# Attention layer in raw Bass: the software pipeline deepened by one step, with per-engine order, PSUM turn order and buffer lookahead rearranged

A Trainium2 kernel in raw Bass, reviewed for correctness before it was run.

## The reference

~~~python
import numpy as np
import jax
import jax.numpy as jnp
def _softmax(x, axis=-1):
    return jax.nn.softmax(x, axis=axis)
def _gelu(x):
    return jax.nn.gelu(x, approximate=True)
def _silu(x):
    return jax.nn.silu(x)
def _sigmoid(x):
    return jax.nn.sigmoid(x)
def _layernorm(x, axis=-1, eps=1e-05):
    m = jnp.mean(x, axis=axis, keepdims=True)
    v = jnp.var(x, axis=axis, keepdims=True)
    return (x - m) / jnp.sqrt(v + eps)
def _scatter_add(tgt, idx, src, axis=0):
    return tgt.at[idx].add(src)
def _segment_sum(src, seg, n):
    return jax.ops.segment_sum(src, seg, n)
kernel_name = 'mk_adj_preln_d1_adj_r2_10f0ae'
def setup_inputs(seed: int=0):
    np.random.seed(seed)
    _w = jnp.asarray
    def _rec_inputs():
        import jax
        import jax.numpy as jnp
        _gk = jax.random.key(seed)
        x = -0.0001538 + 1 * jax.random.normal(jax.random.fold_in(_gk, 1), (128, 128, 384), jnp.float32)
        _w = (1.0 + jnp.arange(128, dtype=jnp.float32)) ** (-0.5)
        _w = _w / _w.mean()
        _pij = jnp.clip(0.125 * _w[:, None] * _w[None, :], 0.0, 1.0)
        _a = jax.random.uniform(jax.random.fold_in(_gk, 2), (128, 128, 128)) < _pij
        _a = jnp.logical_or(_a, jnp.swapaxes(_a, -1, -2))
        _a = jnp.logical_or(_a, jnp.eye(128, dtype=bool))
        _af = _a.astype(jnp.float32)
        _af = _af * jax.random.uniform(jax.random.fold_in(_gk, 3), (128, 128, 128), jnp.float32, 0.05, 4.42607)
        adj = _af
        return (x, adj)
    x, adj = _rec_inputs()
    def _L0_gnn_setup():
        import jax, jax.numpy as jnp
        import numpy as np
        NUM_HEADS = 12
        HIDDEN = 384
        HEAD = HIDDEN // NUM_HEADS
        SCALE = HIDDEN ** (-0.5)
        key = jax.random.key(seed)
        ks = jax.random.split(key, 8)
        B, N = (16, 256)
        std = HIDDEN ** (-0.5)
        return {'x': jax.random.normal(ks[0], (B, N, HIDDEN), dtype=jnp.float32), 'encoding_bias': jax.random.normal(ks[1], (B, N, N), dtype=jnp.float32), 'Wq': jax.random.normal(ks[2], (HIDDEN, HIDDEN), dtype=jnp.float32) * std, 'Wk': jax.random.normal(ks[3], (HIDDEN, HIDDEN), dtype=jnp.float32) * std, 'Wv': jax.random.normal(ks[4], (HIDDEN, HIDDEN), dtype=jnp.float32) * std, 'bv': jax.random.normal(ks[5], (HIDDEN,), dtype=jnp.float32) * 0.01, 'Wo': jax.random.normal(ks[6], (HIDDEN, HIDDEN), dtype=jnp.float32) * std, 'bo': jax.random.normal(ks[7], (HIDDEN,), dtype=jnp.float32) * 0.01}
    _L0_gnn_all = _L0_gnn_setup()
    _L0_gnn_in = {k: v for k, v in _L0_gnn_all.items() if k in ('Wq', 'Wk', 'Wv', 'bv', 'Wo', 'bo')}
    del _L0_gnn_all
    return {'x': x, 'adj': adj, 'L0_gnn_Wq': _L0_gnn_in['Wq'], 'L0_gnn_Wk': _L0_gnn_in['Wk'], 'L0_gnn_Wv': _L0_gnn_in['Wv'], 'L0_gnn_bv': _L0_gnn_in['bv'], 'L0_gnn_Wo': _L0_gnn_in['Wo'], 'L0_gnn_bo': _L0_gnn_in['bo']}
def reference(x, adj, L0_gnn_Wq, L0_gnn_Wk, L0_gnn_Wv, L0_gnn_bv, L0_gnn_Wo, L0_gnn_bo):
    import jax
    import jax.numpy as jnp
    def _L0_gnn_ref(x, encoding_bias, Wq, Wk, Wv, bv, Wo, bo):
        import jax, jax.numpy as jnp
        import numpy as np
        NUM_HEADS = 12
        HIDDEN = 384
        HEAD = HIDDEN // NUM_HEADS
        SCALE = HIDDEN ** (-0.5)
        B, N, _ = x.shape
        q = (x @ Wq.T).reshape(B, N, NUM_HEADS, HEAD)
        k = (x @ Wk.T).reshape(B, N, NUM_HEADS, HEAD)
        v = (x @ Wv.T + bv).reshape(B, N, NUM_HEADS, HEAD)
        a = jnp.einsum('bnhd,bmhd->bhnm', q, k) * SCALE + encoding_bias[:, None, :, :]
        pad_mask = jnp.all(a == 0, axis=-1)
        a = jnp.where(pad_mask[..., None], -jnp.inf, a)
        a = jax.nn.softmax(a, axis=-1)
        a = jnp.nan_to_num(a)
        o = jnp.einsum('bhnm,bmhd->bnhd', a, v).reshape(B, N, HIDDEN)
        return o @ Wo.T + bo
    h = jnp.maximum(_layernorm(x, axis=-1), 0.0)
    x = x + _L0_gnn_ref(h, adj, L0_gnn_Wq, L0_gnn_Wk, L0_gnn_Wv, L0_gnn_bv, L0_gnn_Wo, L0_gnn_bo)
    return x
_drawn_inputs = setup_inputs
def setup_inputs(seed=0):
    import zlib
    import numpy as np
    out = dict(_drawn_inputs(seed))
    spreads = {}
    factors = {'L0_gnn_Wq': 3.928, 'L0_gnn_Wk': 3.898, 'L0_gnn_bv': 5.599, 'L0_gnn_bo': 6.18}
    for name, (base, spread) in spreads.items():
        noise = np.random.default_rng([zlib.crc32(name.encode()), seed]).standard_normal(out[name].shape)
        drawn = base * np.exp(spread * noise) if base else spread * noise
        out[name] = jnp.asarray(drawn.astype(out[name].dtype))
    for name, factor in factors.items():
        out[name] = (out[name] * factor).astype(out[name].dtype)
    return out
~~~

## The kernel before

This version passed the check below.

~~~python
from contextlib import ExitStack
import concourse.bass as bass
from concourse import mybir
F32 = mybir.dt.float32
F32R = mybir.dt.float32r
ALU = mybir.AluOpType
ACT = mybir.ActivationFunctionType
AX_X = mybir.AxisListType.X
HEADS = 12
GROUP = 2
SLOTS = 2 * GROUP
EPS = 1e-5
DMA = 16
TURNS = [(r, name) for r, names in enumerate([
    ["h_t0", "h_t1", "o", "v0", "qk0", "qk1", "qk2", "av"],
    ["o", "v1", "qk3", "qk4", "qk5", "av"],
]) for name in names]
def turn(step, name):
    return step // GROUP * len(TURNS) + TURNS.index((step % GROUP, name))
def group_of(step):
    return step - step % GROUP
def attention_layer(nc, x, adj, wq_t, wk_t, wv_t, wo_t, bv, bo, out):
    graphs, nodes, width = x.shape
    head = width // HEADS
    tiles = width // 128
    quads = 128 // head
    scale = float(width) ** -0.5
    bodies = graphs // SLOTS
    qk_tiles = 2 * tiles
    def count(body, graph, each=1, more=0):
        return body * (SLOTS * each) + (graph * each + more)
    def there(body, graph):
        return not isinstance(body, int) or 0 <= SLOTS * body + graph < graphs
    def wait(eng, semaphore, value):
        if not isinstance(value, int) or value > 0:
            eng.wait_ge(semaphore, value)
    def run(eng, step, ahead, peeled=1):
        last = bodies - 1 - -(-ahead // SLOTS)
        for s in range(-ahead, peeled * SLOTS):
            step(max(s // SLOTS, 0), s - max(s // SLOTS, 0) * SLOTS)
        with eng.Fori(peeled, last + 1) as body:
            for s in range(SLOTS):
                step(body, s)
        for s in range((last + 1) * SLOTS, graphs + 2):
            step(s // SLOTS, s % SLOTS)
    with ExitStack() as ctx:
        def sb(name, shape, dtype=F32):
            return ctx.enter_context(nc.sbuf_tensor(name, [128, *shape], dtype))
        def sem(name):
            return ctx.enter_context(nc.semaphore(name))
        identity = sb("identity", [128])
        minus_half = sb("minus_half", [1])
        minus_one = sb("minus_one", [1])
        eps_column = sb("eps_column", [1])
        bv_rows = sb("bv_rows", [width])
        bo_rows = sb("bo_rows", [width])
        w_names = ["q", "k", "v", "o"]
        w_full = {n: sb(f"w_{n}", [tiles, width]) for n in w_names}
        w_hi = {n: sb(f"w_{n}_hi", [tiles, width], F32R) for n in w_names}
        w_lo = {n: sb(f"w_{n}_lo", [tiles, width], F32R) for n in w_names}
        x_in = sb("x_in", [SLOTS, width])
        x_bo = sb("x_bo", [SLOTS, width])
        adj_in = sb("adj_in", [SLOTS, nodes])
        out_rows = sb("out_rows", [SLOTS, width])
        bn_parts = sb("bn_parts", [SLOTS, 6])
        mean_var = sb("mean_var", [SLOTS, 2])
        var_eps = sb("var_eps", [SLOTS, 1])
        minus_mean = sb("minus_mean", [SLOTS, 1])
        rstd = sb("rstd", [SLOTS, 1])
        h_rows = sb("h_rows", [GROUP, width])
        h_hi = sb("h_hi", [tiles, GROUP, nodes], F32R)
        h_lo = sb("h_lo", [tiles, GROUP, nodes], F32R)
        qk_t = sb("qk_t", [2, qk_tiles, GROUP, nodes])
        v_rows = sb("v_rows", [SLOTS, width])
        scores = sb("scores", [2, tiles, quads, nodes])
        minus_max = sb("minus_max", [2, HEADS])
        max_abs = sb("max_abs", [2, HEADS])
        probs = sb("probs", [2, HEADS, nodes])
        sums = sb("sums", [2, HEADS])
        inverse = sb("inverse", [2, HEADS])
        factor = sb("factor", [2, HEADS])
        attn = sb("attn", [2, HEADS, nodes])
        attn_t = sb("attn_t", [2, HEADS, nodes])
        o_hi = sb("o_hi", [2, tiles, nodes], F32R)
        o_lo = sb("o_lo", [2, tiles, nodes], F32R)
        ps_scores = [ctx.enter_context(nc.psum_tensor(f"ps_scores{j}", [128, 512], F32))
                     for j in range(quads)]
        ps_attn = [ctx.enter_context(nc.psum_tensor(f"ps_attn{n}", [128, 512], F32)) for n in range(2)]
        ps_turn = [ctx.enter_context(nc.psum_tensor(f"ps_turn{n}", [128, 512], F32)) for n in range(2)]
        s_weights = sem("s_weights")
        s_biases = sem("s_biases")
        s_x = [sem(f"s_x{s}") for s in range(SLOTS)]
        s_adj = [sem(f"s_adj{s}") for s in range(SLOTS)]
        s_stored = [sem(f"s_stored{s}") for s in range(SLOTS)]
        s_blank = sem("s_blank")
        s_constants = sem("s_constants")
        s_small = sem("s_small")
        s_h = sem("s_h")
        s_x_bo = sem("s_x_bo")
        s_attn = sem("s_attn")
        s_h_t = sem("s_h_t")
        s_qk = sem("s_qk")
        s_v = sem("s_v")
        s_scores = sem("s_scores")
        s_attn_t = sem("s_attn_t")
        s_av = sem("s_av")
        s_o = sem("s_o")
        s_h_hi = sem("s_h_hi")
        s_qk_out = sem("s_qk_out")
        s_exp = sem("s_exp")
        s_attn_t_out = sem("s_attn_t_out")
        s_o_hi = sem("s_o_hi")
        s_w_hi = sem("s_w_hi")
        s_w_lo = sem("s_w_lo")
        s_parts = sem("s_parts")
        s_stats = sem("s_stats")
        s_h_lo = sem("s_h_lo")
        s_v_out = sem("s_v_out")
        s_biased = sem("s_biased")
        s_max = sem("s_max")
        s_abs = sem("s_abs")
        s_inverse = sem("s_inverse")
        s_factor = sem("s_factor")
        s_o_lo = sem("s_o_lo")
        s_out = sem("s_out")
        block = ctx.enter_context(nc.Block())
        def rows(dram, body, graph):
            return dram[bass.ds(body * SLOTS + graph, 1), :, :].rearrange("g n d -> n (g d)")
        @block.sync
        def _(sp):
            def load_x(body, graph):
                wait(sp, s_x_bo, count(body, graph - SLOTS, 1, 1))
                slot = graph % SLOTS
                sp.dma_start(x_in[:, slot, :], rows(x, body, graph)).then_inc(s_x[slot], DMA)
            def load_adj(body, graph):
                wait(sp, s_biased, count(body, graph - SLOTS + 1, quads))
                slot = graph % SLOTS
                sp.dma_start(adj_in[:, slot, :], rows(adj, body, graph)).then_inc(s_adj[slot], DMA)
            def step(body, s):
                if there(body, s + 3):
                    load_adj(body, s + 3)
                if there(body, s - 2):
                    slot = (s - 2) % SLOTS
                    sp.wait_ge(s_out, count(body, s - 2, 1, 1))
                    sp.dma_start(rows(out, body, s - 2), out_rows[:, slot, :]).then_inc(s_stored[slot], DMA)
                if there(body, s + GROUP) and there(body, s + SLOTS + GROUP):
                    load_x(body, s + SLOTS + GROUP)
            for g in range(SLOTS):
                load_x(0, g)
            for n, w in zip(w_names, [wq_t, wk_t, wv_t, wo_t]):
                sp.dma_start(w_full[n][:], w.rearrange("(t p) n -> p t n", p=128)).then_inc(s_weights, DMA)
            sp.dma_start(bo_rows[:], bo.partition_broadcast(128)).then_inc(s_biases, DMA)
            sp.dma_start(bv_rows[:], bv.partition_broadcast(128)).then_inc(s_biases, DMA)
            run(sp, step, SLOTS + GROUP)
            for s in range(SLOTS):
                sp.wait_ge(s_stored[s], DMA * bodies)
        @block.gpsimd
        def _(pool):
            def scale_of_h(body, graph):
                slot = graph % SLOTS
                pool.wait_ge(s_stats, count(body, graph, 1, 1))
                nc.gpsimd.tensor_tensor(var_eps[:, slot, :], mean_var[:, slot, 1:2], eps_column[:],
                                        ALU.add).then_inc(s_small, 1)
                nc.gpsimd.tensor_tensor(minus_mean[:, slot, :], mean_var[:, slot, 0:1], minus_one[:],
                                        ALU.mult).then_inc(s_small, 1)
                pool.wait_ge(s_small, count(body, graph, 3, 2))
                nc.gpsimd.tensor_tensor(rstd[:, slot, :], var_eps[:, slot, :], minus_half[:],
                                        ALU.pow).then_inc(s_small, 1)
            def wait_for_h(body, graph):
                pool.wait_ge(s_small, count(body, graph, 3, 3))
                wait(pool, s_h_t, count(body, graph - GROUP, 1, 1))
            def make_h(body, graph):
                slot = graph % SLOTS
                nc.gpsimd.tensor_scalar(h_rows[:, graph % GROUP, :], x_in[:, slot, :],
                                        minus_mean[:, slot, :], rstd[:, slot, :],
                                        ALU.add, ALU.mult).then_inc(s_h, 1)
            def add_bo(body, graph):
                slot = graph % SLOTS
                wait(pool, s_out, count(body, graph - SLOTS, 1, 1))
                nc.gpsimd.tensor_tensor(x_bo[:, slot, :], x_in[:, slot, :], bo_rows[:],
                                        ALU.add).then_inc(s_x_bo, 1)
            def normalise(body, graph):
                pool.wait_ge(s_factor, count(body, graph, 1, 1))
                wait(pool, s_attn_t, count(body, graph - 1, tiles))
                b = graph % 2
                for t in range(tiles):
                    of = slice(t * quads, (t + 1) * quads)
                    nc.gpsimd.tensor_tensor(
                        attn[:, b, of, :], probs[:, b, of, :],
                        factor[:, b, of].unsqueeze(2).to_broadcast([128, quads, nodes]),
                        ALU.mult).then_inc(s_attn, 1)
            def step(body, s):
                if there(body, s - 1):
                    normalise(body, s - 1)
                if there(body, s + SLOTS):
                    scale_of_h(body, s + SLOTS)
                    wait_for_h(body, s + SLOTS)
                if there(body, s + GROUP):
                    add_bo(body, s + GROUP)
                if there(body, s + SLOTS):
                    make_h(body, s + SLOTS)
            nc.gpsimd.memset(identity[:], 0.0).then_inc(s_blank, 1)
            nc.gpsimd.memset(minus_half[:], -0.5).then_inc(s_constants, 1)
            nc.gpsimd.memset(minus_one[:], -1.0).then_inc(s_constants, 1)
            nc.gpsimd.memset(eps_column[:], EPS).then_inc(s_constants, 1)
            pool.wait_ge(s_blank, 1)
            nc.gpsimd.affine_select(out=identity[:], in_=identity[:], compare_op=ALU.not_equal,
                                    fill=1.0, base=0, pattern=[[-1, 128]],
                                    channel_multiplier=1).then_inc(s_constants, 1)
            pool.wait_ge(s_constants, 4)
            pool.wait_ge(s_biases, 2 * DMA)
            run(pool, step, SLOTS)
        @block.tensor
        def _(pe):
            def bank(body, s, name):
                before = turn(s, name) - 2
                while before >= turn(-GROUP, "h_t0"):
                    of, (r, n) = before // len(TURNS) * GROUP, TURNS[before % len(TURNS)]
                    if n == "av" and there(body, of + r - 1):
                        pe.wait_ge(s_o_lo, count(body, of + r - 1, 1, 1))
                        break
                    if n == "o" and there(body, of + r - 2):
                        pe.wait_ge(s_out, count(body, of + r - 2, 1, 1))
                        break
                    if n.startswith("qk") and there(body, of + GROUP):
                        pe.wait_ge(s_qk_out, count(body, of + GROUP, qk_tiles // GROUP, int(n[-1]) + 1))
                        break
                    if n[0] in "hv" and there(body, of + GROUP):
                        pe.wait_ge(s_h_lo if n[0] == "h" else s_v_out,
                                   count(body, of + GROUP + int(n[-1]), 1, 1))
                        break
                    before -= 2
                return ps_turn[turn(s, name) % 2]
            def transpose_h(body, s, first, g):
                ps = bank(body, s, f"h_t{g}")
                pe.wait_ge(s_h, count(body, first + g, 1, 1))
                for t in range(tiles):
                    last = nc.tensor.transpose(ps[:, t * nodes:(t + 1) * nodes],
                                               h_rows[:, g, t * 128:(t + 1) * 128], identity[:])
                last.then_inc(s_h_t, 1)
            def split_product(ps, left, right):
                parts = [(0, 0), (0, 1), (1, 0)]
                for t in range(tiles):
                    for n, (a, b) in enumerate(parts):
                        last = nc.tensor.matmul(ps, left(a, t), right(b, t), start=(t == 0 and n == 0),
                                                stop=(t == tiles - 1 and n == len(parts) - 1))
                return last
            def project_qk(body, s, first, tile):
                ps = bank(body, s, f"qk{tile}")
                pe.wait_ge(s_h_lo, count(body, first + GROUP))
                name, c = w_names[tile // tiles], tile % tiles
                split_product(ps[:, 0:GROUP * nodes],
                              lambda a, t: (w_hi, w_lo)[a][name][:, t, c * 128:(c + 1) * 128],
                              lambda b, t: (h_hi, h_lo)[b][:, t, :, :]).then_inc(s_qk, 1)
            def project_v(body, s, first, g):
                ps = bank(body, s, f"v{g}")
                pe.wait_ge(s_h_lo, count(body, first + g, 1, 1))
                split_product(ps[:, 0:width],
                              lambda a, t: (h_hi, h_lo)[a][:, t, g, :],
                              lambda b, t: (w_hi, w_lo)[b]["v"][:, t, :]).then_inc(s_v, 1)
            def make_scores(body, graph):
                first = group_of(graph)
                pair = graph // GROUP % 2
                pe.wait_ge(s_qk_out, count(body, first + GROUP, qk_tiles // GROUP))
                for t in range(tiles):
                    for j in range(quads):
                        if t == 0:
                            wait(pe, s_biased, count(body, graph - 1, quads, j + 1))
                        of = slice(j * head, (j + 1) * head)
                        last = nc.tensor.matmul(ps_scores[j][:, t * nodes:(t + 1) * nodes],
                                                qk_t[of, pair, t, graph % GROUP, :],
                                                qk_t[of, pair, tiles + t, graph % GROUP, :],
                                                start=True, stop=True)
                        if t == tiles - 1:
                            last.then_inc(s_scores, 1)
            def transpose_attn(body, graph, t):
                n = (graph % SLOTS) * tiles + t
                pe.wait_ge(s_attn, count(body, graph, tiles, t + 1))
                wait(pe, s_attn_t_out, count(body, graph, tiles, t - 1))
                for j in range(quads):
                    last = nc.tensor.transpose(ps_attn[n % 2][:, j * nodes:(j + 1) * nodes],
                                               attn[:, graph % 2, t * quads + j, :], identity[:])
                last.then_inc(s_attn_t, 1)
            def attend(body, s, graph):
                ps = bank(body, s, "av")
                pe.wait_ge(s_attn_t_out, count(body, graph + 1, tiles))
                pe.wait_ge(s_v_out, count(body, graph, 1, 1))
                for t in range(tiles):
                    for j in range(quads):
                        c = (t * quads + j) * head
                        last = nc.tensor.matmul(ps[j * head:(j + 1) * head, t * nodes:(t + 1) * nodes],
                                                v_rows[:, graph % SLOTS, c:c + head],
                                                attn_t[:, graph % 2, t * quads + j, :],
                                                start=True, stop=True)
                last.then_inc(s_av, 1)
            def project_out(body, s, graph):
                ps = bank(body, s, "o")
                pe.wait_ge(s_o_lo, count(body, graph, 1, 1))
                split_product(ps[:, 0:width],
                              lambda a, t: (o_hi, o_lo)[a][:, graph % 2, t, :],
                              lambda b, t: (w_hi, w_lo)[b]["o"][:, t, :]).then_inc(s_o, 1)
            def step(body, s):
                now = group_of(s)
                ahead = there(body, now + GROUP)
                k = s % GROUP
                if k == 0 and ahead:
                    transpose_h(body, s, now + GROUP, 0)
                if isinstance(body, int) and SLOTS * body + s == -GROUP:
                    pe.wait_ge(s_w_lo, len(w_names))
                if there(body, s):
                    make_scores(body, s)
                if k == 0 and ahead:
                    transpose_h(body, s, now + GROUP, 1)
                if there(body, s - 2):
                    project_out(body, s, s - 2)
                if ahead:
                    project_v(body, s, now + GROUP, k)
                    project_qk(body, s, now + GROUP, 3 * k)
                if there(body, s - 1):
                    transpose_attn(body, s - 1, 0)
                    transpose_attn(body, s - 1, 1)
                if ahead:
                    project_qk(body, s, now + GROUP, 3 * k + 1)
                if there(body, s - 1):
                    transpose_attn(body, s - 1, 2)
                if ahead:
                    project_qk(body, s, now + GROUP, 3 * k + 2)
                if there(body, s - 1):
                    attend(body, s, s - 1)
            pe.wait_ge(s_constants, 4)
            run(pe, step, GROUP)
        @block.scalar
        def _(act):
            def round_h(body, first, g):
                wait(act, s_qk, count(body, first, qk_tiles // GROUP))
                wait(act, s_v, count(body, first))
                act.wait_ge(s_h_t, count(body, first + g, 1, 1))
                nc.scalar.activation(h_hi[:, :, g, :],
                                     ps_turn[turn(first - GROUP, f"h_t{g}") % 2][:, 0:width].rearrange(
                                         "p (t n) -> p t n", t=tiles), ACT.Relu).then_inc(s_h_hi, 1)
            def copy_qk(body, first, tile):
                pair = first // GROUP % 2
                act.wait_ge(s_qk, count(body, first, qk_tiles // GROUP, tile + 1))
                wait(act, s_scores, count(body, first - GROUP, quads))
                nc.scalar.activation(qk_t[:, pair, tile, :, :],
                                     ps_turn[turn(first - GROUP + tile // 3, f"qk{tile}") % 2][
                                         :, 0:GROUP * nodes].rearrange("p (g n) -> p g n", g=GROUP),
                                     ACT.Copy).then_inc(s_qk_out, 1)
            def copy_attn_t(body, graph, t):
                n = (graph % SLOTS) * tiles + t
                act.wait_ge(s_attn_t, count(body, graph, tiles, t + 1))
                wait(act, s_av, count(body, graph - 1))
                nc.scalar.activation(attn_t[:, graph % 2, t * quads:(t + 1) * quads, :],
                                     ps_attn[n % 2][:].rearrange("p (j n) -> p j n", j=quads),
                                     ACT.Copy).then_inc(s_attn_t_out, 1)
            def exponentials(body, graph, part):
                b = graph % 2
                if part == 0:
                    act.wait_ge(s_max, count(body, graph, 1, 1))
                    wait(act, s_attn, count(body, graph - 1, tiles))
                for h in (2 * part, 2 * part + 1):
                    last = nc.scalar.activation(probs[:, b, h, :], scores[:, b, h // quads, h % quads, :],
                                                ACT.Exp, bias=minus_max[:, b, h:h + 1],
                                                accum_out=sums[:, b, h:h + 1])
                if h == HEADS - 1:
                    last.then_inc(s_exp, 1)
            def round_o(body, graph):
                act.wait_ge(s_av, count(body, graph, 1, 1))
                wait(act, s_o, count(body, graph - 1))
                nc.scalar.activation(o_hi[:, graph % 2, :, :],
                                     ps_turn[turn(graph + 1, "av") % 2][:, 0:width].rearrange(
                                         "p (t n) -> p t n", t=tiles), ACT.Copy).then_inc(s_o_hi, 1)
            def step(body, s):
                now = group_of(s)
                ahead = there(body, now + GROUP)
                k = s % GROUP
                if there(body, s - 2):
                    round_o(body, s - 2)
                if k == 0 and ahead:
                    for g in range(GROUP):
                        round_h(body, now + GROUP, g)
                order = [exponentials, copy_qk, exponentials, copy_attn_t, copy_attn_t, exponentials,
                         copy_qk, copy_attn_t, exponentials, copy_qk, exponentials, exponentials]
                done = dict.fromkeys(order, 0)
                for work in order:
                    n = done[work]
                    done[work] += 1
                    if work is exponentials and there(body, s):
                        exponentials(body, s, n)
                    if work is copy_attn_t and there(body, s - 1):
                        copy_attn_t(body, s - 1, n)
                    if work is copy_qk and ahead:
                        copy_qk(body, now + GROUP, 3 * k + n)
            run(act, step, GROUP)
        @block.vector
        def _(dve):
            def split_weights():
                dve.wait_ge(s_weights, DMA * len(w_names))
                for n in w_names:
                    nc.vector.tensor_copy(w_hi[n][:], w_full[n][:]).then_inc(s_w_hi, 1)
                for k, n in enumerate(w_names):
                    dve.wait_ge(s_w_hi, k + 1)
                    nc.vector.tensor_tensor(w_lo[n][:], w_full[n][:], w_hi[n][:].bitcast(F32),
                                            ALU.subtract).then_inc(s_w_lo, 1)
            def statistics(body, graph):
                slot = graph % SLOTS
                dve.wait_ge(s_x[slot], DMA * (body + (graph // SLOTS + 1)))
                nc.vector.bn_stats(bn_parts[:, slot, :], x_in[:, slot, :]).then_inc(s_parts, 1)
            def wait_for_mean(body, graph):
                dve.wait_ge(s_parts, count(body, graph, 1, 1))
                wait(dve, s_h, count(body, graph - SLOTS, 1, 1))
            def mean(body, graph):
                slot = graph % SLOTS
                nc.vector.bn_aggr(mean_var[:, slot, :], bn_parts[:, slot, :]).then_inc(s_stats, 1)
            def rest_of_h(body, first, g):
                dve.wait_ge(s_h_hi, count(body, first + g, 1, 1))
                nc.vector.scalar_tensor_tensor(
                    out=h_lo[:, :, g, :],
                    in0=ps_turn[turn(first - GROUP, f"h_t{g}") % 2][:, 0:width].rearrange(
                        "p (t n) -> p t n", t=tiles),
                    scalar=0.0, in1=h_hi[:, :, g, :].bitcast(F32),
                    op0=ALU.max, op1=ALU.subtract).then_inc(s_h_lo, 1)
            def bias_v(body, first, g):
                dve.wait_ge(s_v, count(body, first + g, 1, 1))
                wait(dve, s_av, count(body, first + g - SLOTS, 1, 1))
                nc.vector.tensor_tensor(v_rows[:, (first + g) % SLOTS, :],
                                        ps_turn[turn(first - GROUP + g, f"v{g}") % 2][:, 0:width],
                                        bv_rows[:], ALU.add).then_inc(s_v_out, 1)
            def bias_scores(body, graph):
                slot = graph % SLOTS
                dve.wait_ge(s_adj[slot], DMA * (body + (graph // SLOTS + 1)))
                wait(dve, s_exp, count(body, graph - 1))
                for j in range(quads):
                    dve.wait_ge(s_scores, count(body, graph, quads, j + 1))
                    nc.vector.scalar_tensor_tensor(
                        out=scores[:, graph % 2, :, j, :],
                        in0=ps_scores[j][:, 0:tiles * nodes].rearrange("p (t m) -> p t m", t=tiles),
                        scalar=scale,
                        in1=adj_in[:, slot:slot + 1, :].to_broadcast([128, tiles, nodes]),
                        op0=ALU.mult, op1=ALU.add).then_inc(s_biased, 1)
            def maxima(body, graph):
                dve.wait_ge(s_biased, count(body, graph + 1, quads))
                of = scores[:, graph % 2, :, :, :].rearrange("p t j m -> p (t j) m")
                nc.vector.tensor_reduce(minus_max[:, graph % 2, :], of, AX_X, ALU.max,
                                        negate=True).then_inc(s_max, 1)
            def zero_rows(body, graph):
                of = scores[:, graph % 2, :, :, :].rearrange("p t j m -> p (t j) m")
                nc.vector.tensor_reduce(max_abs[:, graph % 2, :], of, AX_X, ALU.max,
                                        apply_absolute_value=True).then_inc(s_abs, 1)
            def factors(body, graph):
                b = graph % 2
                dve.wait_ge(s_exp, count(body, graph, 1, 1))
                nc.vector.reciprocal(inverse[:, b, :], sums[:, b, :]).then_inc(s_inverse, 1)
                dve.wait_ge(s_inverse, count(body, graph, 1, 1))
                dve.wait_ge(s_abs, count(body, graph, 1, 1))
                wait(dve, s_attn, count(body, graph - 1, tiles))
                nc.vector.scalar_tensor_tensor(out=factor[:, b, :], in0=max_abs[:, b, :], scalar=0.0,
                                               in1=inverse[:, b, :], op0=ALU.is_gt,
                                               op1=ALU.mult).then_inc(s_factor, 1)
            def rest_of_o(body, graph):
                dve.wait_ge(s_o_hi, count(body, graph, 1, 1))
                nc.vector.tensor_tensor(
                    o_lo[:, graph % 2, :, :],
                    ps_turn[turn(graph + 1, "av") % 2][:, 0:width].rearrange("p (t n) -> p t n", t=tiles),
                    o_hi[:, graph % 2, :, :].bitcast(F32), ALU.subtract).then_inc(s_o_lo, 1)
            def make_out(body, graph):
                slot = graph % SLOTS
                dve.wait_ge(s_o, count(body, graph, 1, 1))
                dve.wait_ge(s_x_bo, count(body, graph, 1, 1))
                wait(dve, s_stored[slot], DMA * (body + graph // SLOTS))
                nc.vector.tensor_tensor(out_rows[:, slot, :],
                                        ps_turn[turn(graph + 2, "o") % 2][:, 0:width],
                                        x_bo[:, slot, :], ALU.add).then_inc(s_out, 1)
            def step(body, s):
                now = group_of(s)
                ahead = there(body, now + GROUP)
                k = s % GROUP
                if there(body, s - 2):
                    rest_of_o(body, s - 2)
                if k == 0 and ahead:
                    for g in range(GROUP):
                        rest_of_h(body, now + GROUP, g)
                if there(body, s - 1):
                    factors(body, s - 1)
                if there(body, s):
                    bias_scores(body, s)
                if there(body, s - 2):
                    make_out(body, s - 2)
                if there(body, s):
                    maxima(body, s)
                if there(body, s + SLOTS):
                    statistics(body, s + SLOTS)
                    wait_for_mean(body, s + SLOTS)
                if ahead:
                    bias_v(body, now + GROUP, k)
                if there(body, s + SLOTS):
                    mean(body, s + SLOTS)
                if there(body, s):
                    zero_rows(body, s)
                if isinstance(body, int) and SLOTS * body + s == -GROUP - 1:
                    split_weights()
                    dve.wait_ge(s_biases, 2 * DMA)
            run(dve, step, SLOTS, peeled=2)
_INS = ["x", "adj", "L0_gnn_Wq", "L0_gnn_Wk", "L0_gnn_Wv", "L0_gnn_Wo", "L0_gnn_bv", "L0_gnn_bo"]
def kernel(**inputs):
    import numpy as np
    import concourse.bacc as bacc
    from concourse.bass_utils import run_bass_kernel_spmd
    nc = bacc.Bacc("TRN2", target_bir_lowering=False, num_devices=1)
    arrays, args = {}, []
    for name in _INS:
        a = np.asarray(inputs[name])
        if "_W" in name:
            a = a.T
        a = np.ascontiguousarray(a)
        arrays[f"in_{name}"] = a
        args.append(nc.dram_tensor(f"in_{name}", a.shape, mybir.dt.from_np(a.dtype), kind="ExternalInput").ap())
    shape = inputs["x"].shape
    args.append(nc.dram_tensor("out_rows_dram", shape, F32, kind="ExternalOutput").ap())
    attention_layer(nc, *args)
    r = run_bass_kernel_spmd(nc, [arrays], core_ids=[0])
    return r.results[0]["out_rows_dram"]
~~~

## The change

The change gives each graph one more pipeline step between its scores and its output. Exponentials now run one step after the scores, the attention transposes and `attend` two steps after, and the output projection and store three steps after. The V projection moves to the end of each tensor-engine step, and `TURNS`, the bank waits and the readers' `turn(...)` offsets follow. The aim is that each engine mostly waits on work from an earlier step, so the five engines overlap better.

~~~diff
--- before.py
+++ after.py
@@ -11,10 +11,10 @@
 SLOTS = 2 * GROUP
 EPS = 1e-5
 DMA = 16
 TURNS = [(r, name) for r, names in enumerate([
-    ["h_t0", "h_t1", "o", "v0", "qk0", "qk1", "qk2", "av"],
-    ["o", "v1", "qk3", "qk4", "qk5", "av"],
+    ["h_t0", "h_t1", "o", "qk0", "qk1", "qk2", "av", "v0"],
+    ["o", "qk3", "qk4", "qk5", "av", "v1"],
 ]) for name in names]
 def turn(step, name):
     return step // GROUP * len(TURNS) + TURNS.index((step % GROUP, name))
 def group_of(step):
@@ -40,9 +40,9 @@
             step(max(s // SLOTS, 0), s - max(s // SLOTS, 0) * SLOTS)
         with eng.Fori(peeled, last + 1) as body:
             for s in range(SLOTS):
                 step(body, s)
-        for s in range((last + 1) * SLOTS, graphs + 2):
+        for s in range((last + 1) * SLOTS, graphs + 3):
             step(s // SLOTS, s % SLOTS)
     with ExitStack() as ctx:
         def sb(name, shape, dtype=F32):
             return ctx.enter_context(nc.sbuf_tensor(name, [128, *shape], dtype))
@@ -138,21 +138,21 @@
                 sp.dma_start(adj_in[:, slot, :], rows(adj, body, graph)).then_inc(s_adj[slot], DMA)
             def step(body, s):
                 if there(body, s + 3):
                     load_adj(body, s + 3)
-                if there(body, s - 2):
-                    slot = (s - 2) % SLOTS
-                    sp.wait_ge(s_out, count(body, s - 2, 1, 1))
-                    sp.dma_start(rows(out, body, s - 2), out_rows[:, slot, :]).then_inc(s_stored[slot], DMA)
-                if there(body, s + GROUP) and there(body, s + SLOTS + GROUP):
-                    load_x(body, s + SLOTS + GROUP)
+                if there(body, s - 3):
+                    slot = (s - 3) % SLOTS
+                    sp.wait_ge(s_out, count(body, s - 3, 1, 1))
+                    sp.dma_start(rows(out, body, s - 3), out_rows[:, slot, :]).then_inc(s_stored[slot], DMA)
+                if there(body, s + 1) and there(body, s + 1 + SLOTS):
+                    load_x(body, s + 1 + SLOTS)
             for g in range(SLOTS):
                 load_x(0, g)
             for n, w in zip(w_names, [wq_t, wk_t, wv_t, wo_t]):
                 sp.dma_start(w_full[n][:], w.rearrange("(t p) n -> p t n", p=128)).then_inc(s_weights, DMA)
             sp.dma_start(bo_rows[:], bo.partition_broadcast(128)).then_inc(s_biases, DMA)
             sp.dma_start(bv_rows[:], bv.partition_broadcast(128)).then_inc(s_biases, DMA)
-            run(sp, step, SLOTS + GROUP)
+            run(sp, step, SLOTS + 1)
             for s in range(SLOTS):
                 sp.wait_ge(s_stored[s], DMA * bodies)
         @block.gpsimd
         def _(pool):
@@ -194,10 +194,10 @@
                     normalise(body, s - 1)
                 if there(body, s + SLOTS):
                     scale_of_h(body, s + SLOTS)
                     wait_for_h(body, s + SLOTS)
-                if there(body, s + GROUP):
-                    add_bo(body, s + GROUP)
+                if there(body, s + 1):
+                    add_bo(body, s + 1)
                 if there(body, s + SLOTS):
                     make_h(body, s + SLOTS)
             nc.gpsimd.memset(identity[:], 0.0).then_inc(s_blank, 1)
             nc.gpsimd.memset(minus_half[:], -0.5).then_inc(s_constants, 1)
@@ -215,13 +215,13 @@
             def bank(body, s, name):
                 before = turn(s, name) - 2
                 while before >= turn(-GROUP, "h_t0"):
                     of, (r, n) = before // len(TURNS) * GROUP, TURNS[before % len(TURNS)]
-                    if n == "av" and there(body, of + r - 1):
-                        pe.wait_ge(s_o_lo, count(body, of + r - 1, 1, 1))
+                    if n == "av" and there(body, of + r - 2):
+                        pe.wait_ge(s_o_lo, count(body, of + r - 2, 1, 1))
                         break
-                    if n == "o" and there(body, of + r - 2):
-                        pe.wait_ge(s_out, count(body, of + r - 2, 1, 1))
+                    if n == "o" and there(body, of + r - 3):
+                        pe.wait_ge(s_out, count(body, of + r - 3, 1, 1))
                         break
                     if n.startswith("qk") and there(body, of + GROUP):
                         pe.wait_ge(s_qk_out, count(body, of + GROUP, qk_tiles // GROUP, int(n[-1]) + 1))
                         break
@@ -310,24 +310,25 @@
                 if there(body, s):
                     make_scores(body, s)
                 if k == 0 and ahead:
                     transpose_h(body, s, now + GROUP, 1)
-                if there(body, s - 2):
-                    project_out(body, s, s - 2)
+                if there(body, s - 3):
+                    project_out(body, s, s - 3)
+                if ahead:
+                    project_qk(body, s, now + GROUP, 3 * k)
+                if there(body, s - 2):
+                    transpose_attn(body, s - 2, 0)
+                    transpose_attn(body, s - 2, 1)
+                if ahead:
+                    project_qk(body, s, now + GROUP, 3 * k + 1)
+                if there(body, s - 2):
+                    transpose_attn(body, s - 2, 2)
+                if ahead:
+                    project_qk(body, s, now + GROUP, 3 * k + 2)
+                if there(body, s - 2):
+                    attend(body, s, s - 2)
                 if ahead:
                     project_v(body, s, now + GROUP, k)
-                    project_qk(body, s, now + GROUP, 3 * k)
-                if there(body, s - 1):
-                    transpose_attn(body, s - 1, 0)
-                    transpose_attn(body, s - 1, 1)
-                if ahead:
-                    project_qk(body, s, now + GROUP, 3 * k + 1)
-                if there(body, s - 1):
-                    transpose_attn(body, s - 1, 2)
-                if ahead:
-                    project_qk(body, s, now + GROUP, 3 * k + 2)
-                if there(body, s - 1):
-                    attend(body, s, s - 1)
             pe.wait_ge(s_constants, 4)
             run(pe, step, GROUP)
         @block.scalar
         def _(act):
@@ -367,31 +368,33 @@
             def round_o(body, graph):
                 act.wait_ge(s_av, count(body, graph, 1, 1))
                 wait(act, s_o, count(body, graph - 1))
                 nc.scalar.activation(o_hi[:, graph % 2, :, :],
-                                     ps_turn[turn(graph + 1, "av") % 2][:, 0:width].rearrange(
+                                     ps_turn[turn(graph + 2, "av") % 2][:, 0:width].rearrange(
                                          "p (t n) -> p t n", t=tiles), ACT.Copy).then_inc(s_o_hi, 1)
             def step(body, s):
                 now = group_of(s)
                 ahead = there(body, now + GROUP)
                 k = s % GROUP
+                for g in range(GROUP):
+                    if k == 0 and ahead:
+                        round_h(body, now + GROUP, g)
+                    if there(body, s - 1):
+                        for part in range(3 * g, 3 * g + 3):
+                            exponentials(body, s - 1, part)
+                if ahead:
+                    copy_qk(body, now + GROUP, 3 * k)
+                if there(body, s - 2):
+                    copy_attn_t(body, s - 2, 0)
+                    copy_attn_t(body, s - 2, 1)
+                if ahead:
+                    copy_qk(body, now + GROUP, 3 * k + 1)
+                if there(body, s - 2):
+                    copy_attn_t(body, s - 2, 2)
+                if ahead:
+                    copy_qk(body, now + GROUP, 3 * k + 2)
                 if there(body, s - 2):
                     round_o(body, s - 2)
-                if k == 0 and ahead:
-                    for g in range(GROUP):
-                        round_h(body, now + GROUP, g)
-                order = [exponentials, copy_qk, exponentials, copy_attn_t, copy_attn_t, exponentials,
-                         copy_qk, copy_attn_t, exponentials, copy_qk, exponentials, exponentials]
-                done = dict.fromkeys(order, 0)
-                for work in order:
-                    n = done[work]
-                    done[work] += 1
-                    if work is exponentials and there(body, s):
-                        exponentials(body, s, n)
-                    if work is copy_attn_t and there(body, s - 1):
-                        copy_attn_t(body, s - 1, n)
-                    if work is copy_qk and ahead:
-                        copy_qk(body, now + GROUP, 3 * k + n)
             run(act, step, GROUP)
         @block.vector
         def _(dve):
             def split_weights():
@@ -460,44 +463,45 @@
             def rest_of_o(body, graph):
                 dve.wait_ge(s_o_hi, count(body, graph, 1, 1))
                 nc.vector.tensor_tensor(
                     o_lo[:, graph % 2, :, :],
-                    ps_turn[turn(graph + 1, "av") % 2][:, 0:width].rearrange("p (t n) -> p t n", t=tiles),
+                    ps_turn[turn(graph + 2, "av") % 2][:, 0:width].rearrange("p (t n) -> p t n", t=tiles),
                     o_hi[:, graph % 2, :, :].bitcast(F32), ALU.subtract).then_inc(s_o_lo, 1)
             def make_out(body, graph):
                 slot = graph % SLOTS
                 dve.wait_ge(s_o, count(body, graph, 1, 1))
                 dve.wait_ge(s_x_bo, count(body, graph, 1, 1))
                 wait(dve, s_stored[slot], DMA * (body + graph // SLOTS))
                 nc.vector.tensor_tensor(out_rows[:, slot, :],
-                                        ps_turn[turn(graph + 2, "o") % 2][:, 0:width],
+                                        ps_turn[turn(graph + 3, "o") % 2][:, 0:width],
                                         x_bo[:, slot, :], ALU.add).then_inc(s_out, 1)
             def step(body, s):
                 now = group_of(s)
                 ahead = there(body, now + GROUP)
                 k = s % GROUP
-                if there(body, s - 2):
-                    rest_of_o(body, s - 2)
                 if k == 0 and ahead:
-                    for g in range(GROUP):
-                        rest_of_h(body, now + GROUP, g)
+                    rest_of_h(body, now + GROUP, 0)
+                if there(body, s - 1):
+                    zero_rows(body, s - 1)
+                if k == 0 and ahead:
+                    rest_of_h(body, now + GROUP, 1)
+                if there(body, s):
+                    bias_scores(body, s)
+                if there(body, s - 3):
+                    make_out(body, s - 3)
                 if there(body, s - 1):
                     factors(body, s - 1)
-                if there(body, s):
-                    bias_scores(body, s)
-                if there(body, s - 2):
-                    make_out(body, s - 2)
                 if there(body, s):
                     maxima(body, s)
                 if there(body, s + SLOTS):
                     statistics(body, s + SLOTS)
                     wait_for_mean(body, s + SLOTS)
-                if ahead:
-                    bias_v(body, now + GROUP, k)
+                if there(body, s - 2):
+                    rest_of_o(body, s - 2)
                 if there(body, s + SLOTS):
                     mean(body, s + SLOTS)
-                if there(body, s):
-                    zero_rows(body, s)
+                if ahead:
+                    bias_v(body, now + GROUP, k)
                 if isinstance(body, int) and SLOTS * body + s == -GROUP - 1:
                     split_weights()
                     dve.wait_ge(s_biases, 2 * DMA)
             run(dve, step, SLOTS, peeled=2)
~~~

## The check

The check is the build for the chip, then a run in the instruction-level simulator with its race detector on. The run must end, and the outputs must be finite and agree with the reference within bounds. The ways it can end:

A. it passes
B. a data race: two accesses to the same memory (SBUF, PSUM or DRAM) that nothing orders, a PSUM bank conflict among them
C. a semaphore race: a wait that different increments can meet, or an increment or clear that is not ordered with a wait and can change what the wait sees
D. deadlock or hang: instructions wait on each other for ever, whether the build finds the cycle, the simulator stops, or the run times out
E. NaN or inf turns up in an output or on the way
F. wrong values: finite, but they differ from the reference by more than the check allows
G. a read of memory that was never written or still holds another tile's data, or an access out of bounds
H. the build refuses the kernel: no space, an operand or instruction that the hardware rules do not allow, or a check of the builder such as low-precision accumulation
I. the chip stops the program with an error

## The review, before the run

The sizes are 128 graphs, `tiles`=3, `quads`=4, `SLOTS`=4 and 32 bodies.

**PSUM turns (highest risk).** The PE order in a pair of steps is h_t0, h_t1, o, qk0, qk1, qk2, av, v0, then o, qk3, qk4, qk5, av, v1. This equals the new `TURNS`. There are 14 turns, so bank parity repeats: bank 0 holds h_t0, o, qk1, av, o, qk4, av, and bank 1 holds the rest.
- Each bank reuse waits for the last reader two turns back. h_t0 waits `s_o_lo` of `of + r - 2` = now-3, which is the graph attended at step now-1.
- h_t1 waits `s_v_out` of now+1, and qk1 waits `s_out` of s-3. qk3 waits v0's `s_v_out`, and v0 and v1 wait the qk2 and qk5 copies.
- Readers use `turn(graph + 2, "av")` and `turn(graph + 3, "o")`, matching `attend(body, s, s - 2)` and `project_out(body, s, s - 3)`.
- When a turn is absent the search falls back correctly. At step 1, qk4 skips o and av and finds qk1. At step 126, o skips h_t0 and finds av of graph 123.
- The Trainium skill's PSUM page says two engines on one bank and quadrant collide even when both read. ACT then DVE on h_t and av is serialised by `s_h_hi` and `s_o_hi`.

**SBUF reuse.**
- `h_hi`/`h_lo`: v1 now ends its step, and `round_h` still waits `s_v` ≥ first and `s_qk` ≥ 3·first. Safe.
- `scores`: `bias_scores(g)` waits `s_exp` ≥ g-1, so the exponentials of g-2 are done. `zero_rows(g-2)` ran at DVE step g-1, and `factors(g-2)` waited for its `s_abs`. Safe.
- `max_abs`, `inverse`: rewritten at step g+1 and last read by `factors(g-2)`. At step g, `rest_of_o(g-2)` waits a chain through av, attn and `s_factor` of g-2. Safe.
- `zero_rows` has no wait of its own, but `maxima` of the same graph waited for all `s_biased` one step earlier.
- `probs`, `sums`: exponentials wait `s_attn` through g-2. `minus_max` is covered by `s_exp` before `maxima`.
- `attn`, `attn_t`, `o_hi`, `o_lo`: the waits name g-2 and are independent of step distance. Safe.
- `v_rows`: written for s+2 in step s, after `s_av` of s-2. Four slots are exactly enough.
- `x_in`: `load_x(s+5)` waits `s_x_bo` of s+1, issued in Pool step s by `add_bo(body, s + 1)`. `make_h` of that graph is earlier in Pool order.
- `x_bo`: waits `s_out` of g-4. `out_rows`: waits `s_stored`.

**Deadlock.** The tightest cycles were followed.
- Pool step s waits DVE step s for `factors(s-1)`, `mean(s+4)` and `make_out(s-3)`. DVE step s needs Pool only through step s-1.
- `rest_of_o(s-2)` now stands before `mean(s+4)`. It needs `round_o(s-2)`, then `attend(s-2)`, then `normalise(s-2)` from Pool step s-1. No cycle.
- ACT and PE agree on the order qk 3k, attention 0 and 1, qk 3k+1, attention 2, qk 3k+2, av.
- `zero_rows(s-1)` precedes `factors(s-1)` in DVE order, so the `s_abs` wait can be met.
- ACT's second `round_h` sits after three exponential parts of s-1. These need only DVE step s-1 and Pool step s-2.

**Loop ends.** SP has ahead = 5, so it loops over bodies 1 to 29, and its largest load is 29·4+3+5 = 124. PE, ACT and Pool loop over 1 to 30, and DVE over 2 to 30. `range(..., graphs + 3)` reaches step 130, where graph 127 is projected, added and stored. At the start, SP step -1 loads x 4 after `add_bo(0)` in Pool step -1, which needs only x 0 to 3. Each output slot gets 32 stores, equal to `DMA * bodies`.

**Semaphores.** Compute semaphores have one incrementing engine. The per-slot DMA semaphores have one transfer in flight, which meets the DMA page's advice of one semaphore per in-flight slot.

**Numerics and build.** The operations, shapes and dtypes are unchanged; only order and offsets move.

**Least trusted place:** same-engine reuse of `max_abs` and `inverse` on DVE, argued above through the transitive chain of `rest_of_o`. It holds with numbers.

A 92%, B 3%, C 0.5%, D 2.5%, E 0.3%, F 1%, G 0.3%, H 0.3%, I 0.1%.

Forecast: A

## The result

The version passed the check.

## Which parts matter

Each of these was run through the same check:

- the change without its part at lines 15 to 44 (from `["h_t0", "h_t1", "o", "v0", "qk0", "qk1", "qk2", "av"],`) of the kernel before: deadlocked ("DeadlockException: Deadlock detected! / simulate(): machine quiescent with 19 timeline(s) still parked — deadlock: /   core 0 I-1893: parked on SemWait { wait: SyncWait { sync_type: semaphore, id: 121, ant_name: Some("s_qk"), wait_mode: sem_ge_imm, wait_value: Some(2), wait_reg: None }, receive_overhead_ns: 8 }")
- the change without its part at lines 142 to 154 (from `if there(body, s - 2):`) of the kernel before: passed the check
- the change without its part at lines 198 to 223 (from `if there(body, s + GROUP):`) of the kernel before: deadlocked ("DeadlockException: Deadlock detected! / simulate(): machine quiescent with 26 timeline(s) still parked — deadlock: /   core 0 I-1951: parked on SemWait { wait: SyncWait { sync_type: semaphore, id: 120, ant_name: Some("s_h_t"), wait_mode: sem_ge_imm, wait_value: Some(5), wait_reg: None }, receive_overhead_ns: 8 }")

## Why

The change moves each graph's exponentials, attention product and output one step later. That needs the PE's issue order, `TURNS` and the graph numbers in the `bank` waits to move together. Two of the three runs show what happens when one of them is left behind.

**`TURNS` against PE order.** New `TURNS` ends each step with `"av", "v0"` or `"av", "v1"`, and the PE issues `attend` and then `project_v` last. A bank wait therefore names work issued earlier.

The run with the old lists deadlocked on `s_qk` with wait value 2. By count this is ACT's `copy_qk` for tile 1 of the first group, at step -2.
- In the old lists v0 is turn 3 and qk1 is turn 5. `bank` for qk1 therefore waits for v0's `s_v_out` to reach 1.
- In the new PE code, `project_v` stands after all three `project_qk` calls of the step.
- PE waits for DVE's `bias_v`, and `bias_v` waits for `s_v` from a PE instruction further down.

That part also put `graphs + 2` back, but the stall comes long before the loop's tail. By reading (not run alone), without step 130 graph 127 is never stored, and SP's last `sp.wait_ge(s_stored[s], DMA * bodies)` stops at 31 of 32 stores.

**Why V goes last.** `bias_v` for graph s+2 waits for `s_av` of graph s-2, because `v_rows` has four slots. That graph is now attended in the same PE step. By reading (not run), V kept before the qk tiles would make qk1 wait for `bias_v`, hence for an `attend` still ahead of it.

**Graph numbers in `bank`.** The av turn at step `of + r` now holds graph `of + r - 2`, and the o turn holds `of + r - 3`. The run with the old numbers (and the old `add_bo`) deadlocked on `s_h_t` with wait value 5.
- At step 2, h_t0 is turn 14, and two back is turn 12, the av of step 1. The old number names graph 0 and waits for `s_o_lo` to reach 1.
- PE issues `attend` of graph 0 only later in step 2, so this `transpose_h` never starts and `s_h_t` stays at 4.
- By count the printed waiter is ACT's `round_h` for graph 4. Pool's wait for the same value lies behind `normalise(1)`, which cannot proceed.

**`add_bo(body, s + 1)`.** The same run put `s + GROUP` back, but the value 5 comes from the bank half. By reading (not run alone), the old line would also lock.
- At an odd Pool step s it waits for `make_out(s-2)`, which needs `project_out(s-2)` in PE step s+1.
- Before `project_out`, that step issues `transpose_h` of graph s+4, which needs `make_h(s+4)`, and `make_h` stands after `add_bo` in Pool step s.

**SP order.** The run with the old store step and x lookahead passed. Every wait in SP's step names a graph (`s_out`, `s_x_bo`, `s_biased`), not a step, so what it guards does not change with the step at which the transfer is issued. That the old order does not lock either is what the run shows; the check passes without that part.

**SBUF reuse (by reading, not run).**
- `bias_scores(g)` waits for `s_exp` of g-2, and `factors(g-2)` has already waited for `s_abs`.
- `exponentials(g)` waits for `s_attn` through g-2.
- `max_abs` and `inverse` are rewritten at step g+1, after `rest_of_o(g-2)` at step g. That wait reaches back through `s_o_hi`, `s_av` and `s_attn` to `s_factor` of g-2.

The evidence does not isolate the reordering of the PE, ACT and DVE steps. By reading (not run), the readers' new `turn(graph + 2, "av")` and `turn(graph + 3, "o")` pick the same bank as the old offsets would: in the new `TURNS` both av turns (6 and 12) and both o turns (2 and 8) are even, and a cycle has 14 turns. No timing is shown, so whether the deeper pipeline is faster is not settled.

## On a chip

The pass says nothing about speed on a chip: no timing is shown. It also leaves open any path that the run did not execute. Order matters for shared banks, because the Trainium skill's PSUM page says a collision on hardware is neither arbitrated nor stalled and ends in an error status, often with wrong data.

## The review in hindsight

The forecast was right. The deciding step was the walk through the PE order: "This equals the new `TURNS`", followed by "h_t0 waits `s_o_lo` of `of + r - 2` = now-3, which is the graph attended at step now-1". The two deadlocked runs break exactly these two statements. The remark that Pool step s waits on DVE step s, for `factors(s-1)`, `mean(s+4)` and `make_out(s-3)`, also matters, since by reading the old `add_bo` would have closed a cycle.

There is one real weakness. The review treated the bank waits as protection against races, and its deadlock section contains no bank wait. A bank wait that names work issued later on PE locks the engine instead, which is how both runs failed. It also did not say why V could not stay before the qk tiles, although it had the fact at hand under `v_rows`. The place it called least trusted, `max_abs` and `inverse`, was touched by none of the runs.

## What to carry to other kernels

When a hand-written pipeline gains a step, list the issue order of the engine that rotates the banks and compare it item by item with the table that computes the bank waits. For each wait, find the instruction that raises the semaphore and confirm that it does not depend on something later in the waiter's own code: in the runs above, a stale table and a stale graph number both ended in deadlock. Waits that name a data item can survive a change of lookahead, as the old SP order did here, but this must be checked for each engine.
